# A change to a kernel

A Trainium2 kernel in raw Bass. Each change is traced through the code before it is run; then its result is given, and at the end why.

## The inputs

The reference program's inputs, by name, type and shape:

~~~text
x: float32 [1, 256, 256]
ctx_1024: float32 [1, 4096, 256]
fside_BxSxS2_0: float32 [1, 256, 4096]
mask_BxSxS2_ik1: int32 [1, 256, 4096]
mask_Bx1xS2_bf1: bool [1, 1, 4096]
L0_xattn_wq_k: float32 [256, 256]
L0_xattn_wq_b: float32 [256]
L0_xattn_wk_k: float32 [256, 256]
L0_xattn_wk_b: float32 [256]
L0_xattn_wv_k: float32 [256, 256]
L0_xattn_wv_b: float32 [256]
L0_xattn_wo_k: float32 [256, 256]
L0_xattn_wo_b: float32 [256]
L0_attn_Wq: float32 [256, 256]
L0_attn_Wk: float32 [256, 256]
L0_attn_Wv: float32 [256, 256]
L0_attn_Wo: float32 [256, 256]
L0_ffn_router_w: float32 [256, 8]
L0_ffn_router_b: float32 [8]
L0_ffn_expert_w: float32 [8, 256, 256]
L0_ffn_expert_b: float32 [8, 256]
L1_xattn_wq_kernel: float32 [256, 256]
L1_xattn_wq_bias: float32 [256]
L1_xattn_wk_kernel: float32 [256, 256]
L1_xattn_wk_bias: float32 [256]
L1_xattn_wv_kernel: float32 [256, 256]
L1_xattn_wv_bias: float32 [256]
L1_xattn_wo_kernel: float32 [256, 256]
L1_xattn_wo_bias: float32 [256]
L1_attn_g: float32 [1, 1, 256]
L1_attn_b: float32 [1, 1, 256]
L1_attn_w_qkv: float32 [256, 3072]
L1_attn_w_out: float32 [1024, 256]
L1_attn_b_out: float32 [256]
L1_ffn_Wg: float32 [8, 256]
L1_ffn_W1: float32 [8, 512, 256]
L1_ffn_W2: float32 [8, 256, 512]
L1_ffn_W3: float32 [8, 512, 256]
L2_xattn_Wk: float32 [256, 256]
L2_xattn_bk: float32 [256]
L2_xattn_Wv: float32 [256, 256]
L2_xattn_bv: float32 [256]
L2_xattn_Wq: float32 [256, 256]
L2_xattn_bq: float32 [256]
L2_xattn_Wo: float32 [256, 256]
L2_xattn_bo: float32 [256]
L2_attn_W1: float32 [256, 256]
L2_attn_b1: float32 [256]
L2_attn_W2: float32 [256, 256]
L2_attn_b2: float32 [256]
L2_attn_W3: float32 [256, 256]
L2_attn_b3: float32 [256]
L2_attn_W4: float32 [256, 256]
L2_attn_b4: float32 [256]
L2_ffn_Wg: float32 [8, 256, 256]
L2_ffn_Wu: float32 [8, 256, 256]
L2_ffn_Wd: float32 [8, 256, 256]
L2_ffn_Wr: float32 [256, 8]
L2_ffn_temperature: float32 [1]
L3_xattn_Wq: float32 [256, 256]
L3_xattn_bq: float32 [256]
L3_xattn_Wk: float32 [256, 256]
L3_xattn_bk: float32 [256]
L3_xattn_Wv: float32 [256, 256]
L3_xattn_bv: float32 [256]
L3_xattn_Wo: float32 [256, 256]
L3_xattn_bo: float32 [256]
L3_attn_gamma: float32 [256]
L3_attn_beta: float32 [256]
L3_attn_Wg: float32 [256, 256]
L3_attn_bg: float32 [256]
L3_attn_Wc: float32 [256, 256]
L3_attn_bc: float32 [256]
L3_ffn_w1: float32 [256, 1024]
L3_ffn_b1: float32 [1024]
L3_ffn_w2: float32 [1024, 256]
L3_ffn_b2: float32 [256]
~~~

## The kernel

This version passes the check below. Parts that the changes do not touch are left out, as marked.

~~~python
import math
from contextlib import ExitStack
import concourse.bass as bass
from concourse import mybir
F32 = mybir.dt.float32
BF16 = mybir.dt.bfloat16
I32 = mybir.dt.int32
U32 = mybir.dt.uint32
U8 = mybir.dt.uint8
ALU = mybir.AluOpType
ACT = mybir.ActivationFunctionType
AX = mybir.AxisListType
P = 128
D = 256
NT = 256
QT = NT // P
CT = D // P
KEYS = 4096
KT = KEYS // P
H = 16
HD = D // H
LAYERS = 4
CHUNK = 512
NCHUNK = KEYS // CHUNK
GROUP = 4
# ... lines 26 to 37 stand in the diff
class Sems:
    def __init__(self, nc, ctx, prefix):
        self.nc, self.prefix, self.made = nc, prefix, {}
        ctx.callback(self.clear)
    def clear(self):
        for sem in self.made.values():
# ... lines 44 to 49 left out
class Chain:
    def __init__(self, eng, sem):
        self.eng, self.sem, self.n = eng, sem, 0
    def __call__(self, ins):
        self.n += 1
        ins.then_inc(self.sem, 1)
        self.eng.wait_ge(self.sem, self.n)
def wait_apart(eng, sem, value, least):
    value = value if isinstance(value, int) else eng.to_reg(value)
    eng.wait_ge(sem, least)
    eng.wait_ge(sem, value)
class Core:
    pass
def norm_dve(c, dve, S, src, dst, n=0):
    for t in range(QT):
        dve.bn_stats(c.stats[:, t, :], src[:, t, :]).then_inc(S("norm_stats"), 1)
# ... lines 66 to 69 left out
    dve.tensor_scalar(c.var[:, :], c.moments[:, :, 1], EPS, None, ALU.add).then_inc(S("norm_var"), 1)
    dve.wait_ge(S("norm_rstd"), n + 1)
    for t in range(QT):
        dve.tensor_scalar(dst[:, t, :], src[:, t, :], c.moments[:, t, 0:1], c.rstd[:, t:t + 1],
                          ALU.subtract, ALU.mult).then_inc(S("norm_done"), 1)
def norm_pool(c, pool, S, n=0):
    pool.wait_ge(S("norm_var"), n + 1)
    pool.tensor_tensor(c.rstd[:, :], c.var[:, :], c.minus_half[:, :], ALU.pow).then_inc(S("norm_rstd"), 1)
# ... lines 78 to 91 left out
def add_stream_dve(c, dve, S, bank):
    dve.tensor_tensor(c.x[:, :, :], c.ps[:, bank, :].rearrange("p (t d) -> p t d", t=QT), c.x[:, :, :],
                      ALU.add).then_inc(S("x_added"), 1)
    dve.wait_ge(S("x_added"), 1)
def constants(c):
    nc = c.nc
    with ExitStack() as ctx:
        S = Sems(nc, ctx, "const")
        block = ctx.enter_context(nc.Block())
        @block.sync
        def _(sp):
            sp.dma_start(c.x[:, :, :], c.a["x"].rearrange("(t p) d -> p t d", p=P)).then_inc(S("loaded"), 16)
            sp.dma_start(c.rows[:, :, :], c.a["rows"]).then_inc(S("loaded"), 16)
            sp.dma_start(c.wq[:, :, :], c.a["wq4"][0, :, :].rearrange("(t p) n -> p t n", p=P)).then_inc(S("loaded"), 16)
# ... lines 106 to 115 stand in the diff
            for g in range(4):
                pool.affine_select(out=c.fold[:, :], in_=c.fold[:, :], compare_op=ALU.not_equal, fill=1.0,
                                   base=-32 * g, pattern=[[-1, 32]], channel_multiplier=1).then_inc(S("placed"), 1)
                pool.wait_ge(S("placed"), 3 + g)
            for at in (0, 2 * P):
                pool.affine_select(out=c.tri[:, at:at + P], in_=c.tri[:, at:at + P], compare_op=ALU.is_ge, fill=0.0,
                                   base=0, pattern=[[1, P]], channel_multiplier=-1).then_inc(S("placed"), 1)
            pool.memset(c.den16[:, HD:HD + 1], 1.0).then_inc(S("placed"), 1)
# ... lines 124 to 127 left out
def project_context(c):
    nc = c.nc
# ... lines 130 to 136 stand in the diff
        ctxT = sb("ctxT", [P, CT, KEYS], F32)
        wk = sb("wk", [P, CT, D], F32)
# ... lines 139 to 141 left out
        kp = sb("kp", [P, 4, 3, CHUNK], BF16)
# ... lines 143 to 145 left out
        block = ctx.enter_context(nc.Block())
# ... lines 147 to 158 left out
        def _(sp):
# ... lines 160 to 162 left out
            for j, (src, _) in enumerate(masks):
# ... lines 164 to 168 left out
                sp.dma_start(dst, src).then_inc(S(f"mask_loaded{j % 2}"), 16)
            sp.dma_start(c.gT[:, :, :], c.a["gT"].rearrange("(k p) q -> p k q", p=P)).then_inc(S("g_loaded"), 16)
            for n in range(4):
                sp.sem_inc(S(f"k_stored{n}"), 16)
            for n in range(2):
                sp.sem_inc(S(f"v_stored{n}"), 16)
            with sp.Fori(0, LAYERS) as l:
                for n in range(NK):
                    sp.wait_ge(S("k_split"), NK * l + n + 1 + PRIMED)
                    for part in range(3):
                        sp.dma_start(c.kparts[bass.ds(l, 1), part, (n // NCHUNK) * P:(n // NCHUNK + 1) * P,
                                              (n % NCHUNK) * CHUNK:(n % NCHUNK + 1) * CHUNK]
                                     .rearrange("o p k -> (o p) k"), kp[:, n % 4, part, :]).then_inc(S(f"k_stored{n % 4}"), 16)
                for n in range(NV):
                    sp.wait_ge(S("v_staged"), KT * l + VB * (n + 1) + PRIMED)
                    sp.dma_start(vout[bass.ds(l, 1), :, :, n * VB:(n + 1) * VB, :].rearrange("o p h k e -> (o p) h k e"),
                                 vst[:, n % 2, :, :, :]).then_inc(S(f"v_stored{n % 2}"), 16)
            for n in range(4):
                sp.wait_ge(S(f"k_stored{n}"), 48 * (NK // 4) * LAYERS + 16)
            for n in range(2):
                sp.wait_ge(S(f"v_stored{n}"), 16 * (NV // 2) * LAYERS + 16)
            sp.wait_ge(S("g_loaded"), 16)
        @block.tensor
        def _(pe):
            for j in range(NCHUNK):
                pe.wait_ge(S(f"ctx_loaded{j}"), 16)
            pe.sem_inc(S("k_psum"), PRIMED)
            with pe.Fori(0, LAYERS) as l:
# ... lines 197 to 205 left out
                for k in range(KT):
                    if k >= 2:
                        pe.wait_ge(S("v_staged"), KT * l + k - 1 + PRIMED)
# ... lines 209 to 213 left out
        def _(act):
            with act.Fori(0, LAYERS) as l:
                act.wait_ge(S("k_psum"), NK * l + PRIMED)
# ... lines 217 to 221 left out
                act.wait_ge(S("v_staged"), KT * l + PRIMED)
                act.dma_start(wv[:, :, :], c.a["wv4"][bass.ds(l, 1), :, :].rearrange("o (t p) n -> p (o t) n", p=P))\
                   .then_inc(S("wv_loaded"), 16)
                act.dma_start(bv[:, :], c.a["bv4"][bass.ds(l, 1), :].to_broadcast((P, D))).then_inc(S("wv_loaded"), 16)
                act.wait_ge(S("wk_loaded"), 32 * l + 32)
                for n in range(NK):
                    act.wait_ge(S("k_psum"), NK * l + n + 1 + PRIMED)
# ... lines 229 to 232 left out
        def _(dve):
            dve.sem_inc(S("k_rest"), 2)
            dve.sem_inc(S("v_staged"), PRIMED)
            for j, (_, dst) in enumerate(masks):
                dve.wait_ge(S(f"mask_loaded{j % 2}"), 16 * (j // 2 + 1))
                src = raw[:, j % 2, :]
                if len(dst.shape) == 3:
                    src = src.rearrange("p (k q) -> p k q", q=NT)
                dve.tensor_scalar(dst, src, -1.0, -NEG, ALU.add, ALU.mult).then_inc(S("mask_made"), 1)
            with dve.Fori(0, LAYERS) as l:
                dve.wait_ge(S("wk_loaded"), 32 * l + 32)
                for n in range(NK):
                    dve.wait_ge(S("k_first"), NK * l + n + 1)
                    dve.wait_ge(S("k_split"), NK * l + max(n - 1, 0) + PRIMED)
                    dve.scalar_tensor_tensor(out=rest[:, n % 2, :], in0=c.ps[:, n % 2, :],
                                             scalar=bk[:, n // NCHUNK:n // NCHUNK + 1], in1=kp[:, n % 4, 0, :],
                                             op0=ALU.add, op1=ALU.subtract).then_inc(S("k_rest"), 1)
                dve.wait_ge(S("wv_loaded"), 32 * l + 32)
                for k in range(KT):
                    dve.wait_ge(S("v_psum"), KT * l + k + 1)
                    if k % VB == 0:
                        dve.wait_ge(S(f"v_stored{(k // VB) % 2}"), 16 * (NV // 2) * l + 16 * (k // VB // 2) + 16)
                    dve.tensor_tensor(vst[:, (k // VB) % 2, :, k % VB, :],
                                      c.ps[:, 2 + k % 2, 0:D].rearrange("p (h e) -> p h e", h=H),
                                      bv[:, :].rearrange("p (h e) -> p h e", h=H), ALU.add).then_inc(S("v_staged"), 1)
        @block.gpsimd
        def _(pool):
            pool.sem_inc(S("k_split"), PRIMED)
            with pool.Fori(0, LAYERS) as l:
                for n in range(NK):
                    wait_apart(pool, S("k_rest"), NK * l + n + 3, 2)
                    pool.tensor_copy(kp[:, n % 4, 1, :], rest[:, n % 2, :]).then_inc(S("k_second"), 1)
# ... lines 265 to 270 stand in the diff
        S = Sems(nc, ctx, f"q{l}")
        sb = lambda name, shape, dt: ctx.enter_context(nc.sbuf_tensor(f"{name}_q{l}", shape, dt))
# ... lines 273 to 278 stand in the diff
            norm_dve(c, dve, S, c.x, c.xn)
            link = Chain(dve, S("q_step"))
            dve.wait_ge(S("q_scaled"), 1)
            link(dve.tensor_copy(qp[:, 0, :], qf[:, :]))
            link(dve.tensor_tensor(rest[:, 0, :], qf[:, :], qp[:, 0, :], ALU.subtract))
            link(dve.tensor_copy(qp[:, 1, :], rest[:, 0, :]))
            dve.tensor_tensor(qp[:, 2, :], rest[:, 0, :], qp[:, 1, :], ALU.subtract).then_inc(S("q_split"), 1)
# ... lines 286 to 291 stand in the diff
            turn_pe(c, pe, S, c.xn, 0, "x_turned")
            pe.wait_ge(S("xT_ready"), 1)
# ... lines 294 to 301 left out
        def _(act):
            act.wait_ge(S("x_turned"), 1)
            act.activation(c.xT[:, :, :], c.ps[:, 0, :].rearrange("p (t n) -> p t n", t=CT), ACT.Copy)\
               .then_inc(S("xT_ready"), 1)
            act.wait_ge(S("q_psum"), 1)
# ... lines 307 to 331 stand in the diff
        mrest = sb("mrest", [1, 2, NT], F32)
# ... lines 333 to 340 stand in the diff
        st_bank = [c.ps[:, 2:4, :].rearrange("p b n -> p (b n)"), c.ps[:, 4:6, :].rearrange("p b n -> p (b n)")]
# ... lines 342 to 378 stand in the diff
            sp.dma_start(c.wo[:, :, :], c.a["wo4"][l, :, :].rearrange("(t p) n -> p t n", p=P)).then_inc(S("weights"), 16)
            if l + 1 < LAYERS:
                sp.dma_start(c.wq[:, :, :], c.a["wq4"][l + 1, :, :].rearrange("(t p) n -> p t n", p=P))\
                  .then_inc(S("weights"), 16)
# ... lines 383 to 392 stand in the diff
                pe.matmul(s_bank[chunk % 2], qop[0:r_first, u, t * P:(t + 1) * P],
                          kop[0:r_first, u, j * CHUNK:(j + 1) * CHUNK], start=True, stop=True).then_inc(S("s_psum"), 1)
            def by_keys(n, u, g):
                pe.wait_ge(S("exp_done"), n + 1)
                for j in range(GROUP):
                    k = g * GROUP + j
                    out = st_bank[g % 2][:, j * NT:(j + 1) * NT]
                    ins = pe.matmul(out, kop[0:R_ALL, u, k * P:(k + 1) * P], qop[0:R_ALL, u, :],
                                    start=(j % 2 == 0), stop=(not by_query and j % 2 == 1))
                    if by_query and j % 2 == 1:
# ... lines 403 to 411 stand in the diff
                        pe.matmul(acc_bank[32 * j:32 * j + 32, h2 * NT:(h2 + 1) * NT], c.den16[:, :],
                                  prob[:, g % NP, j * NT:(j + 1) * NT], start=(g == 0), stop=False,
                                  skip_group_check=True)
# ... lines 415 to 426 stand in the diff
                    ins = pe.matmul(mrow_out[:, t * P:(t + 1) * P], nmax[:, h2, t:t + 1], c.ident[:, :],
                                    start=True, stop=True)
                ins.then_inc(S("max_turned"), 1)
# ... lines 430 to 474 stand in the diff
                act.wait_ge(S("max_turned"), h + 1)
                act.wait_ge(S("max_split"), h - 1 + PRIMED)
                act.activation(mrow[:, h2, :], mrow_out, ACT.Copy).then_inc(S("max_row"), 1)
# ... lines 478 to 484 stand in the diff
                    for g in range(NGROUP):
                        n = NGROUP * h + g
# ... lines 487 to 504 stand in the diff
                t, j = chunk // NCHUNK, chunk % NCHUNK
                if not by_query:
                    dve.wait_ge(S("s_psum"), n + 1)
                if by_query:
                    wait_apart(dve, S("s_psum"), n + 1, 1)
                    dve.wait_ge(S("s_read"), n + 1)
                    dve.tensor_tensor_reduce(out=dump[:, chunk % 2, :], in0=s_bank[chunk % 2],
# ... lines 512 to 517 left out
            def row_max(h, h2):
                dve.wait_ge(S("s_read"), SC * h + SC + 2)
                if not isinstance(h, int) or h >= 2:
                    dve.wait_ge(S("max_turned"), h - 1)
                dve.tensor_reduce(nmax[:, h2, :], best[:, h2, :].rearrange("p (t j) -> p t j", t=QT), AX.X, ALU.max,
# ... lines 523 to 530 stand in the diff
                folded = fold_out.rearrange("p (t e) -> p t e", t=QT)
                dve.wait_ge(S("folded"), h + 1)
                dve.reciprocal(rden[:, :], folded[:, :, HD]).then_inc(S("den_inverted"), 1)
                dve.wait_ge(S("den_inverted"), h + 1)
# ... lines 535 to 541 stand in the diff
                    for g in range(NGROUP):
                        if not (last and u >= 2):
                            for i in range(2):
                                chunk_max(SC * (h + 2) + 2 * g + i, h2, 2 * g + i)
                            if g == NGROUP - 1:
# ... lines 547 to 567 stand in the diff
                wait_apart(pool, S("max_row"), h + 1, 1)
                pool.tensor_copy(mpart[:, h2, 0, :], mrow[:, h2, :]).then_inc(S("max_step"), 1)
                pool.wait_ge(S("max_step"), 3 * h + 1)
                pool.tensor_tensor(mrest[:, h2, :], mrow[:, h2, :], mpart[:, h2, 0, :], ALU.subtract)\
                    .then_inc(S("max_step"), 1)
                wait_apart(pool, S("max_step"), 3 * h + 2, 1)
                pool.tensor_copy(mpart[:, h2, 1, :], mrest[:, h2, :]).then_inc(S("max_step"), 1)
# ... lines 575 to 586 stand in the diff
            pool.wait_ge(S("values_cleared"), 1)
# ... lines 588 to 598 stand in the diff
                        if u == 0:
                            pool.wait_ge(S("max_placed3"), 16 * t + 16)
                        else:
                            pool.wait_ge(S(f"max_placed{u - 1}"), 16 * t + 16)
# ... lines 603 to 617 stand in the diff
            pe.wait_ge(S("attT_ready"), 1)
            by_tokens_pe(c, pe, [c.ps[:, 1, t * D:(t + 1) * D] for t in range(QT)], c.xT, c.wo[:, :, :],
                         c.row(f"bo{l}")).then_inc(S("out_psum"), 1)
        @block.scalar
        def _(act):
            act.wait_ge(S("att_turned"), 1)
            act.activation(c.xT[:, :, :], c.ps[:, 0, :].rearrange("p (t n) -> p t n", t=CT), ACT.Copy)\
               .then_inc(S("attT_ready"), 1)
        @block.vector
        def _(dve):
            dve.wait_ge(S("out_psum"), 1)
            add_stream_dve(c, dve, S, 1)
def turn_act(c, act, S, bank=0, n=0):
# ... lines 631 to 643 left out
def taylor(c):
    nc = c.nc
    G = H // 4
    with ExitStack() as ctx:
        S = Sems(nc, ctx, "taylor")
        sb = lambda name, shape, dt: ctx.enter_context(nc.sbuf_tensor(f"t_{name}", shape, dt))
# ... lines 650 to 655 left out
        vop = sb("vop", [P, QT, H, 32], F32)
# ... lines 657 to 660 left out
        block = ctx.enter_context(nc.Block())
        @block.sync
        def _(sp):
            for tile, name in ((wq, "t_wq"), (wk, "t_wk"), (wv, "t_wv"), (wo, "t_wo")):
                sp.dma_start(tile[:, :, :], tiles(c.a[name])).then_inc(S("weights"), 16)
            sp.wait_ge(S("weights"), 64)
        @block.gpsimd
        def _(pool):
            norm_pool(c, pool, S)
            pool.memset(vop[:, :, :, HD:32], 0.0).then_inc(S("vop_zero"), 1)
            pool.wait_ge(S("vop_zero"), 1)
            pool.memset(vop[:, :, :, HD:HD + 1], 1.0).then_inc(S("vop_ones"), 1)
        @block.tensor
        def _(pe):
# ... lines 675 to 686 left out
            def scores(g):
                for j in range(4):
# ... lines 689 to 691 left out
                    rows = slice(32 * j, 32 * j + HD)
# ... lines 693 to 695 left out
            def values(g):
                if g >= 2:
                    pe.wait_ge(S("acc_read"), g - 1)
                for j in range(4):
                    n = 4 * g + j
                    pe.wait_ge(S("weighted"), n + 1)
# ... lines 702 to 704 left out
                ins.then_inc(S("pv_psum"), 1)
# ... lines 706 to 726 left out
        def sums(act, g):
            act.wait_ge(S("pv_psum"), g + 1)
            if g >= 2:
                act.wait_ge(S("turned_back"), g - 1)
            act.activation(acc[:, g % 2, :], c.ps[:, 6 + g % 2, 0:NT], ACT.Copy).then_inc(S("acc_read"), 1)
        @block.scalar
        def _(act):
# ... lines 734 to 737 left out
            act.activation(vop[:, :, :, 0:HD].rearrange("p t h e -> p (t h) e"),
                           c.ps[:, 5, :].rearrange("p (n e) -> p n e", e=HD), ACT.Copy).then_inc(S("v_ready"), 1)
            for g in range(G):
                for j in range(4):
                    n = 4 * g + j
                    act.wait_ge(S("s_psum"), n + 1)
                    if n >= 4:
                        act.wait_ge(S("weighted"), n - 3)
# ... lines 746 to 752 left out
        def _(dve):
# ... lines 754 to 757 left out
            def normalise(g):
                dve.wait_ge(S("turned_back"), g + 1)
                folded = c.ps[:, 5, 0:QT * P].rearrange("p (t j e) -> p t j e", t=QT, j=4)
                link(dve.tensor_scalar(den[:, :, :], folded[:, :, :, HD], 1e-12, None, ALU.add))
                link(dve.reciprocal(den[:, :, :], den[:, :, :]))
                dve.tensor_tensor(c.att[:, :, 64 * g:64 * g + 64].rearrange("p t (j e) -> p t j e", j=4),
                                  folded[:, :, :, 0:HD], den[:, :, :].unsqueeze(3).to_broadcast((P, QT, 4, HD)),
                                  ALU.mult).then_inc(S("normalised"), 1)
            for g in range(G):
                for j in range(4):
                    n = 4 * g + j
                    dve.wait_ge(S("squared"), n + 1)
                    if n >= 8:
                        dve.wait_ge(S("pv_psum"), g - 1)
                    dve.scalar_tensor_tensor(out=weight[:, n % 8, :], in0=square[:, j, :], scalar=1.0,
                                             in1=c.tri[:, :], op0=ALU.add, op1=ALU.mult).then_inc(S("weighted"), 1)
# ... lines 774 to 782 left out
        S = Sems(nc, ctx, "first")
        sb = lambda name, shape, dt: ctx.enter_context(nc.sbuf_tensor(f"f_{name}", shape, dt))
# ... lines 785 to 797 left out
        block = ctx.enter_context(nc.Block())
        @block.sync
        def _(sp):
            sp.dma_start(router[:, :, :], tiles(c.a["f_router"])).then_inc(S("router"), 16)
            sp.dma_start(router_b[:, :], c.a["f_router_b"]).then_inc(S("router"), 16)
            sp.dma_start(bias[:, :, :], c.a["f_bias"]).then_inc(S("router"), 16)
            for e in range(E):
                sp.dma_start(w[:, e, :, :], tiles(c.a["f_w"][e, :, :])).then_inc(S(f"expert{e}"), 16)
        @block.gpsimd
        def _(pool):
            norm_pool(c, pool, S)
# ... lines 809 to 822 left out
        def _(act):
            turn_act(c, act, S)
            act.wait_ge(S("top_found"), 1)
            for t in range(QT):
                act.activation(ex[:, t, :], logits[:, t, :], ACT.Exp, bias=ntop[:, t:t + 1],
                               accum_out=total[:, t:t + 1]).then_inc(S("exp_done"), 1)
# ... lines 829 to 854 left out
def frames(c):
    nc = c.nc
    HN, DH, FR = 16, 64, 64
    INNER = HN * DH
    M = INNER // P
    with ExitStack() as ctx:
        S = Sems(nc, ctx, "frames")
        sb = lambda name, shape, dt: ctx.enter_context(nc.sbuf_tensor(f"m_{name}", shape, dt))
# ... lines 863 to 879 left out
        block = ctx.enter_context(nc.Block())
        cols = [slice(0, P), slice(P, 3 * P)]
        @block.sync
        def _(sp):
            sp.dma_start(gb[:, 0, :], c.a["m_g"].to_broadcast((P, D))).then_inc(S("scales"), 16)
            sp.dma_start(gb[:, 1, :], c.a["m_b"].to_broadcast((P, D))).then_inc(S("scales"), 16)
            for k in range(3):
                sp.dma_start(w[:, k, :, :], tiles(c.a["m_w"])[:, :, k * INNER:(k + 1) * INNER]).then_inc(S(f"w{k}"), 16)
            sp.dma_start(wo[:, :, :], tiles(c.a["m_wo"])).then_inc(S("wo"), 16)
            sp.dma_start(bo[:, :], c.a["m_bo"]).then_inc(S("wo"), 16)
        @block.gpsimd
        def _(pool):
            norm_pool(c, pool, S)
            pool.memset(mask[:, :], 0.0).then_inc(S("mask"), 1)
            pool.wait_ge(S("mask"), 1)
            pool.memset(mask[0:FR, FR:2 * FR], NEG).then_inc(S("mask"), 1)
            pool.memset(mask[0:FR, P + 3 * FR:P + 4 * FR], NEG).then_inc(S("mask"), 1)
            norm_pool(c, pool, S, 1)
        @block.tensor
        def _(pe):
# ... lines 900 to 937 left out
            def values(h):
# ... lines 939 to 944 left out
                hs = slice(h * DH, (h + 1) * DH)
# ... lines 946 to 1067 left out
def experts_dve(c, dve, S, HT, silu, share):
    HB = HT // 2
    def add(e):
# ... lines 1071 to 1101 left out
        S = Sems(nc, ctx, "choose")
        sb = lambda name, shape, dt: ctx.enter_context(nc.sbuf_tensor(f"e_{name}", shape, dt))
# ... lines 1104 to 1120 left out
        block = ctx.enter_context(nc.Block())
        @block.sync
        def _(sp):
            sp.dma_start(router[:, :, :], tiles(c.a["e_router"])).then_inc(S("router"), 16)
            load_experts(c, sp, S, "e", w1, w3, w2)
        @block.gpsimd
        def _(pool):
            norm_pool(c, pool, S)
# ... lines 1129 to 1143 left out
        def _(act):
            turn_act(c, act, S)
            act.wait_ge(S("top_found"), 1)
            act.activation(ex[:, :], score[:, :], ACT.Exp, bias=ntop[:, :]).then_inc(S("exp_done"), 1)
            experts_act(c, act, S, HT, silu)
# ... lines 1149 to 1173 left out
        S = Sems(nc, ctx, "plain")
        sb = lambda name, shape, dt: ctx.enter_context(nc.sbuf_tensor(f"s_{name}", shape, dt))
# ... lines 1176 to 1185 left out
        block = ctx.enter_context(nc.Block())
        @block.sync
        def _(sp):
            sp.dma_start(b[:, :, :], c.a["s_b"]).then_inc(S("weights"), 16)
            for k in range(4):
                sp.dma_start(w[:, k, :, :], tiles(c.a["s_w"][k, :, :])).then_inc(S("weights"), 16)
        @block.gpsimd
        def _(pool):
            norm_pool(c, pool, S)
# ... lines 1195 to 1256 left out
def zone_experts(c):
# ... lines 1258 to 1262 left out
    with ExitStack() as ctx:
        S = Sems(nc, ctx, "zone")
        sb = lambda name, shape, dt: ctx.enter_context(nc.sbuf_tensor(f"z_{name}", shape, dt))
# ... lines 1266 to 1282 left out
        block = ctx.enter_context(nc.Block())
        @block.sync
        def _(sp):
            sp.dma_start(router[:, :, :], tiles(c.a["z_router"])).then_inc(S("router"), 16)
            sp.dma_start(temp[:, :], c.a["z_temp"].to_broadcast((P, 1))).then_inc(S("router"), 16)
            load_experts(c, sp, S, "z", w1, w3, w2)
        @block.gpsimd
        def _(pool):
            norm_pool(c, pool, S)
        @block.tensor
        def _(pe):
            pe.wait_ge(S("norm_done"), QT)
            turn_pe(c, pe, S, c.xn, 0, "turned")
            pe.wait_ge(S("xT_ready"), 1)
            pe.wait_ge(S("router"), 32)
            by_tokens_pe(c, pe, [c.ps[:, 7, t * E:(t + 1) * E] for t in range(QT)], c.xT, router, None)\
                .then_inc(S("logits"), 1)
            experts_pe(c, pe, S, w1, w3, w2, HT)
# ... lines 1301 to 1351 left out
def recurrence(c):
    nc = c.nc
    with ExitStack() as ctx:
        S = Sems(nc, ctx, "gru")
        sb = lambda name, shape, dt: ctx.enter_context(nc.sbuf_tensor(f"r_{name}", shape, dt))
# ... lines 1357 to 1363 left out
        block = ctx.enter_context(nc.Block())
        @block.sync
        def _(sp):
            sp.dma_start(gb[:, 0, :], c.a["r_g"].to_broadcast((P, D))).then_inc(S("scales"), 16)
            sp.dma_start(gb[:, 1, :], c.a["r_b"].to_broadcast((P, D))).then_inc(S("scales"), 16)
            sp.dma_start(b[:, :, :], c.a["r_bias"]).then_inc(S("weights"), 16)
            for k in range(2):
                sp.dma_start(w[:, k, :, :], tiles(c.a["r_w"][k, :, :])).then_inc(S("weights"), 16)
        @block.gpsimd
        def _(pool):
            norm_pool(c, pool, S)
            norm_pool(c, pool, S, 1)
# ... lines 1376 to 1389 left out
        def _(act):
            turn_act(c, act, S)
            act.wait_ge(S("z_psum"), 1)
            act.activation(z[:, :, :], c.ps[:, 1, :].rearrange("p (m n) -> p m n", n=NT), ACT.Sigmoid)\
               .then_inc(S("z_ready"), 1)
        @block.vector
        def _(dve):
# ... lines 1397 to 1400 left out
            dve.tensor_tensor(c.x[:, :, :], c.x[:, :, :], c.xn[:, :, :], ALU.add).then_inc(S("norm_added"), 1)
            dve.wait_ge(S("z_ready"), 1)
            dve.tensor_scalar(keep[:, :, :], z[:, :, :], -1.0, 1.0, ALU.mult, ALU.add).then_inc(S("gates"), 1)
# ... lines 1404 to 1418 left out
        S = Sems(nc, ctx, "ffn")
        sb = lambda name, shape, dt: ctx.enter_context(nc.sbuf_tensor(f"g_{name}", shape, dt))
# ... lines 1421 to 1425 left out
        block = ctx.enter_context(nc.Block())
        @block.sync
        def _(sp):
            sp.dma_start(b1[:, :], c.a["g_b1"]).then_inc(S("w1"), 16)
            sp.dma_start(w1[:, :, :], tiles(c.a["g_w1"])).then_inc(S("w1"), 16)
            sp.dma_start(b2[:, :], c.a["g_b2"]).then_inc(S("w2"), 16)
            sp.dma_start(w2[:, :, :], tiles(c.a["g_w2"])).then_inc(S("w2"), 16)
        @block.gpsimd
        def _(pool):
            norm_pool(c, pool, S)
# ... lines 1436 to 1450 left out
        def _(act):
            turn_act(c, act, S)
            for m in range(HT):
                act.wait_ge(S("h_psum"), m + 1)
                act.activation(hT[:, m, :], c.ps[:, 1 + m % 6, 0:NT], ACT.Gelu, bias=b1[:, m:m + 1])\
                   .then_inc(S("gelu_done"), 1)
        @block.vector
        def _(dve):
            norm_dve(c, dve, S, c.x, c.xn)
            dve.wait_ge(S("out_psum"), 1)
            add_stream_dve(c, dve, S, 7)
def program(nc, a, out, steps=None):
    ctx = ExitStack()
    with ctx:
        c = Core()
        c.nc, c.a = nc, a
        sb = lambda name, shape, dt: ctx.enter_context(nc.sbuf_tensor(name, shape, dt))
# ... lines 1468 to 1472 left out
        c.rows = sb("rows", [1, len(ROWS), D], F32)
# ... lines 1474 to 1478 left out
        c.fold = sb("fold", [P, 32], F32)
# ... lines 1480 to 1487 left out
        c.var = sb("var", [P, QT], F32)
        c.rstd = sb("rstd", [P, QT], F32)
# ... lines 1490 to 1495 stand in the diff
            sb = lambda name, shape, dt: masks.enter_context(nc.sbuf_tensor(name, shape, dt))
            c.neg_q = sb("neg_q", [P, QT, KEYS], BF16)
            c.neg_k = sb("neg_k", [P, KT, NT], BF16)
            with nc.sbuf_tensor("gT", [P, KT, NT], F32) as c.gT:
# ... lines 1500 to 1520 left out
        S = Sems(nc, ctx, "end")
        block = ctx.enter_context(nc.Block())
        @block.sync
        def _(sp):
            sp.dma_start(out.rearrange("(t p) d -> p t d", p=P), c.x[:, :, :]).then_inc(S("stored"), 16)
            sp.wait_ge(S("stored"), 16)
# ... lines 1527 to 1539 left out
def lay_out(inputs, np):
# ... lines 1541 to 1582 left out
    rows = [i[n] for n in bias["q"] + bias["o"]]
    out["rows"] = np.stack(rows)[None]
    return out
~~~

## The check

Each version is built for the chip and then run in the instruction-level simulator with its race detector on. The run must end, and the outputs must be finite and agree with the reference within bounds. A version can fail by a data race, a semaphore race, a deadlock, NaN or inf, wrong values, a read of memory that it has not written, or a refusal by the build. The simulator fills memory that was never written with NaN and refuses most reads of bytes that still belong to an earlier tile.

## Change 1, to the kernel above

~~~diff
--- before.py
+++ after.py
@@ -26,12 +26,15 @@
 NGROUP = KT // GROUP
 UNROLL = 4
 NP = 4
+LAG = 2
 Q_SCALE = float(HD) ** -0.5
+KEYED = 2
 PRIMED = 1
 NEG = -(2.0 ** 100)
 E = 8
 EPS = 1e-5
-PAIRS = [(0, 0), (0, 1), (1, 0), (1, 1), (2, 0), (2, 1), (0, 2)]
+PARTS_BESIDE = [3, 2, 2]
+PAIRS = [(k, q) for k, n in enumerate(PARTS_BESIDE) for q in range(n)]
 R_MASK = len(PAIRS) * HD
 R_MAX = R_MASK + 1
 R_ALL = R_MAX + 3
@@ -106,10 +109,12 @@
             sp.wait_ge(S("loaded"), 48)
         @block.gpsimd
         def _(pool):
+            pool.memset(c.ops.kop[96:P, :, :], 1.0).then_inc(S("kop_ones"), 1)
             for k, (tile, value) in enumerate([(c.ident, 0.0), (c.identb, 0.0), (c.fold, 0.0), (c.ones, 1.0),
                                                (c.minus_half, -0.5), (c.tri, 0.5), (c.den16, 0.0)]):
                 pool.memset(tile[:, :], value).then_inc(S("filled"), 1)
             pool.wait_ge(S("filled"), 7)
+            pool.wait_ge(S("kop_ones"), 1)
             for tile in (c.ident, c.identb):
                 pool.affine_select(out=tile[:, :], in_=tile[:, :], compare_op=ALU.not_equal, fill=1.0, base=0,
                                    pattern=[[-1, P]], channel_multiplier=1).then_inc(S("placed"), 1)
@@ -130,7 +135,7 @@
     NK = CT * NCHUNK
     VB = 8
     NV = KT // VB
-    PIECE = 2048
+    PIECE = 1024
     with ExitStack() as ctx:
         S = Sems(nc, ctx, "kv")
         sb = lambda name, shape, dt: ctx.enter_context(nc.sbuf_tensor(name, shape, dt))
@@ -265,6 +270,24 @@
                     pool.wait_ge(S("k_second"), NK * l + n + 1)
                     pool.tensor_tensor(kp[:, n % 4, 2, :], rest[:, n % 2, :], kp[:, n % 4, 1, :], ALU.subtract)\
                         .then_inc(S("k_split"), 1)
+class Operands:
+    def __init__(self, c, ctx):
+        self.c = c
+        self.kop = ctx.enter_context(c.nc.sbuf_tensor("kop", [P, UNROLL, KEYS], BF16))
+        self.vraw = ctx.enter_context(c.nc.sbuf_tensor("vraw", [P, UNROLL, KT * HD], F32))
+        self.S = Sems(c.nc, ctx, "ops")
+    def load(self, eng, l, h, u):
+        at = 0
+        for part, n in enumerate(PARTS_BESIDE):
+            src = self.c.kparts[l, part, :, :].rearrange("(h x) k -> h x k", h=H)[bass.ds(h, 1), :, :]
+            eng.dma_start(self.kop[at:at + n * HD, u, :], src.to_broadcast((n, HD, KEYS)))\
+               .then_inc(self.S(f"k_loaded{u}"), 16)
+            at += n * HD
+        src = self.c.vals[l, :, :].rearrange("p (h n) -> p h n", h=H)[:, bass.ds(h, 1), :]
+        eng.dma_start(self.vraw[:, u, :], src.rearrange("p o n -> p (o n)")).then_inc(self.S(f"v_loaded{u}"), 16)
+    def load_first(self, eng, l):
+        for u in range(UNROLL):
+            self.load(eng, l, u, u)
 def queries(c, l):
     nc = c.nc
     with ExitStack() as ctx:
@@ -273,6 +296,8 @@
         qf = sb("qf", [P, CT * NT], F32)
         rest = sb("qrest", [P, 2, CT * NT], F32)
         qp = sb("qp", [P, 3, CT * NT], BF16)
+        raw8 = sb("raw8", [1, KEYS], U8) if l == KEYED else None
+        neg_row = sb("neg_row", [1, KEYS], BF16) if l == KEYED else None
         block = ctx.enter_context(nc.Block())
         @block.vector
         def _(dve):
@@ -286,6 +311,10 @@
         @block.gpsimd
         def _(pool):
             norm_pool(c, pool, S)
+            if l == KEYED:
+                pool.wait_ge(S("keymask_loaded"), 16)
+                pool.wait_ge(S("norm_rstd"), 1)
+                pool.tensor_scalar(neg_row[:, :], raw8[:, :], -1.0, -NEG, ALU.add, ALU.mult).then_inc(S("neg_made"), 1)
         @block.tensor
         def _(pe):
             pe.wait_ge(S("norm_done"), QT)
@@ -307,25 +336,32 @@
             act.mul(qf[:, :], c.ps[:, 1, :], Q_SCALE).then_inc(S("q_scaled"), 1)
         @block.sync
         def _(sp):
+            if l == KEYED:
+                sp.dma_start(raw8[:, :], c.a["mask_keys"]).then_inc(S("keymask_loaded"), 16)
+            if l == 0:
+                c.ops.load_first(sp, 0)
             sp.wait_ge(S("q_split"), 1)
             for part in range(3):
                 sp.dma_start(c.qparts[part, :, :].rearrange("(t p) q -> p t q", p=P),
                              qp[:, part, :].rearrange("p (t q) -> p t q", t=CT)).then_inc(S("q_stored"), 16)
+            if l == KEYED:
+                sp.wait_ge(S("neg_made"), 1)
+                sp.dma_start(c.ops.kop[R_MASK:R_MASK + 1, :, :],
+                             neg_row[0:1, :].unsqueeze(1).to_broadcast((1, UNROLL, KEYS))).then_inc(S("mask_placed"), 16)
+                sp.wait_ge(S("mask_placed"), 16)
             sp.wait_ge(S("q_stored"), 48)
 def attend(c, l, by_query, weighted):
     nc = c.nc
     TURNS = H // UNROLL
     SC = QT * NCHUNK
-    KEYED = not by_query and l == 2
+    ops, kop, vraw = c.ops, c.ops.kop, c.ops.vraw
     with ExitStack() as ctx:
         S = Sems(nc, ctx, f"att{l}")
         sb = lambda name, shape, dt: ctx.enter_context(nc.sbuf_tensor(f"{name}_a{l}", shape, dt))
-        kop = sb("kop", [P, UNROLL, KEYS], BF16)
         qop = sb("qop", [P, UNROLL, NT], BF16)
-        vall = sb("vall", [P, H, KT * HD], F32)
         vop = sb("vop", [P, 2, KT, 32], F32)
         prob = sb("prob", [P, NP, GROUP * NT], F32)
-        used = sb("used", [P, 2, GROUP * NT], F32) if weighted else prob
+        used = sb("used", [P, NP, GROUP * NT], F32) if weighted else prob
         best = sb("best", [P, 2, SC], F32)
         nmax = sb("nmax", [P, 2, QT], F32)
         mrow = sb("mrow", [1, 2, NT], F32)
@@ -333,8 +369,6 @@
         mpart = sb("mpart", [1, 2, 3, NT], BF16)
         acc = sb("acc", [P, 2, NT], F32)
         rden = sb("rden", [P, QT], F32)
-        raw8 = sb("raw8", [1, KEYS], U8) if KEYED else None
-        neg_row = sb("neg_row", [1, KEYS], BF16) if KEYED else None
         dump = sb("dump", [P, 2, CHUNK], BF16) if by_query else None
         block = ctx.enter_context(nc.Block())
         s_bank = [c.ps[:, 0, :], c.ps[:, 1, :]]
@@ -342,37 +376,30 @@
         acc_bank = c.ps[:, 6, :]
         fold_out = c.ps[:, 7, 0:QT * 32]
         mrow_out = c.ps[0:1, 7, 256:256 + NT]
-        kp = c.kparts[l, :, :, :].rearrange("s (h e) k -> s h e k", h=H)
-        qp = c.qparts.rearrange("s (h e) q -> s h e q", h=H)
-        r_first = R_MASK + 1 if KEYED else R_MASK
+        qp = c.qparts.rearrange("s (h x) q -> s h x q", h=H)
+        r_first = R_MASK + 1 if l == KEYED else R_MASK
         @block.sync
         def _(sp):
-            def operands(h, u):
-                hs = bass.ds(h, 1)
-                for b, (k_part, q_part) in enumerate(PAIRS):
-                    rows = slice(b * HD, (b + 1) * HD)
-                    sp.dma_start(kop[rows, u, :], kp[k_part, hs, :, :].rearrange("o e k -> (o e) k"))\
-                      .then_inc(S(f"operands{u}"), 16)
-                    sp.dma_start(qop[rows, u, :], qp[q_part, hs, :, :].rearrange("o e q -> (o e) q"))\
-                      .then_inc(S(f"operands{u}"), 16)
+            def load_q(h, u):
+                at = 0
+                for n in PARTS_BESIDE:
+                    sp.dma_start(qop[at:at + n * HD, u, :],
+                                 qp[0:n, bass.ds(h, 1), :, :].rearrange("s o x q -> s (o x) q"))\
+                      .then_inc(S(f"q_loaded{u}"), 16)
+                    at += n * HD
             def maximum(h, u):
                 sp.wait_ge(S("max_split"), h + 1 + PRIMED)
                 sp.dma_start(qop[R_MAX:R_MAX + 3, u, :], mpart[0:1, u % 2, :, :]).then_inc(S(f"max_placed{u}"), 16)
-            if KEYED:
-                sp.dma_start(raw8[:, :], c.a["mask_keys"]).then_inc(S("keymask_loaded"), 16)
-            sp.wait_ge(S("ones_set"), 2)
-            sp.dma_start(vall[:, :, :], c.vals[l, :, :].rearrange("p (h n) -> p h n", h=H)).then_inc(S("values"), 16)
+            sp.wait_ge(S("qop_set"), 1)
             for u in range(UNROLL):
-                if KEYED:
-                    sp.wait_ge(S("neg_made"), 1)
-                    sp.dma_start(kop[R_MASK:R_MASK + 1, u, :], neg_row[0:1, :]).then_inc(S(f"operands{u}"), 16)
-                operands(u, u)
+                load_q(u, u)
             maximum(0, 0)
             maximum(1, 1)
             with sp.Fori(0, TURNS - 1) as t:
                 for u in range(UNROLL):
                     wait_apart(sp, S("st_psum"), NGROUP * UNROLL * t + NGROUP * (u + 1), 1)
-                    operands(UNROLL * t + u + UNROLL, u)
+                    load_q(UNROLL * t + u + UNROLL, u)
+                    ops.load(sp, l, UNROLL * t + u + UNROLL, u)
                     maximum(UNROLL * t + u + 2, (u + 2) % UNROLL)
             maximum(H - 2, (H - 2) % UNROLL)
             maximum(H - 1, (H - 1) % UNROLL)
@@ -383,10 +410,11 @@
             sp.wait_ge(S("weights"), 32 if l + 1 < LAYERS else 16)
             for u in range(UNROLL):
                 sp.wait_ge(S(f"max_placed{u}"), 16 * TURNS + 16 * (u == 3))
-        def loaded(eng, u, t):
-            eng.wait_ge(S(f"operands{u}"), 16 * KEYED + 32 * len(PAIRS) * t + 32 * len(PAIRS))
         @block.tensor
         def _(pe):
+            def loaded(u, t):
+                pe.wait_ge(ops.S(f"k_loaded{u}"), 48 * t + 48 * (TURNS * l + 1))
+                pe.wait_ge(S(f"q_loaded{u}"), 48 * t + 48)
             def by_queries(n, u, chunk):
                 pe.wait_ge(S("s_read"), n + 1)
                 t, j = chunk // NCHUNK, chunk % NCHUNK
@@ -403,9 +431,10 @@
                         ins = pe.matmul(st_bank[g % 2][:, (j - 1) * NT:(j + 1) * NT], c.identb[:, :],
                                         c.neg_k[:, k - 1:k + 1, :], start=False, stop=True)
                 ins.then_inc(S("st_psum"), 1)
-            def values(n, h2, g, h=None):
+            def values(h, h2, g):
+                n = NGROUP * h + g
                 pe.wait_ge(S("exp_done"), n + 3)
-                if h is not None:
+                if g == 0:
                     pe.wait_ge(S("acc_read"), h + PRIMED)
                 if weighted:
                     for j in range(GROUP):
@@ -415,12 +444,12 @@
                     pe.wait_ge(S("weighted"), n + 1)
                 for j in range(GROUP):
                     ins = pe.matmul(acc_bank[32 * j:32 * j + 32, h2 * NT:(h2 + 1) * NT],
-                                    vop[:, h2, g * GROUP + j, :], used[:, g % (2 if weighted else NP), j * NT:(j + 1) * NT],
+                                    vop[:, h2, g * GROUP + j, :], used[:, g % NP, j * NT:(j + 1) * NT],
                                     start=(g == 0 and not weighted), stop=(g == NGROUP - 1), skip_group_check=True)
                 ins.then_inc(S("pv_psum"), 1)
             def turn_max(h, h2, folded):
-                if folded is not None:
-                    pe.wait_ge(S("head_done"), folded + PRIMED)
+                if not isinstance(folded, int) or folded > 0:
+                    pe.wait_ge(S("head_done"), folded)
                 pe.wait_ge(S("max_found"), h + 1)
                 pe.wait_ge(S("max_row"), h)
                 for t in range(QT):
@@ -430,45 +459,50 @@
             def fold(h, h2, rows):
                 pe.wait_ge(S("max_row"), rows)
                 pe.wait_ge(S("acc_read"), h + 1 + PRIMED)
-                pe.wait_ge(S("head_done"), h + PRIMED)
+                if not isinstance(h, int) or h > 0:
+                    pe.wait_ge(S("head_done"), h)
                 for t in range(QT):
                     ins = pe.matmul(fold_out[:, t * 32:(t + 1) * 32], acc[:, h2, t * P:(t + 1) * P], c.fold[:, :],
                                     start=True, stop=True)
                 ins.then_inc(S("folded"), 1)
-            def turn(t, last):
+            def turn(t, first=False, last=False):
                 for u in range(UNROLL):
                     h = UNROLL * t + u
                     h2, u2 = u % 2, (u + 2) % UNROLL
+                    ahead = not (last and u >= 2)
                     pe.wait_ge(S(f"max_placed{u}"), 16 * t + 16 + 16 * (u == 3))
-                    if not (last and u >= 2):
-                        loaded(pe, u2, t + (u + 2) // UNROLL)
+                    if ahead:
+                        loaded(u2, t + (u + 2) // UNROLL)
                     pe.wait_ge(S("v_filled"), h + 1)
                     for g in range(NGROUP):
-                        n = NGROUP * h + g
-                        by_keys(n, u, g)
-                        if g > 0:
-                            values(n - 1, h2, g - 1, h if g == 1 else None)
-                        elif u > 0:
-                            values(n - 1, 1 - h2, NGROUP - 1)
-                        if not (last and u >= 2):
+                        by_keys(NGROUP * h + g, u, g)
+                        if g < LAG and not (first and u == 0):
+                            values(h - 1, 1 - h2, NGROUP - LAG + g)
+                        if g > LAG:
+                            values(h, h2, g - LAG)
+                        if ahead:
                             for i in range(2):
                                 by_queries(SC * (h + 2) + 2 * g + i, u2, 2 * g + i)
+                        if g == LAG:
+                            values(h, h2, 0)
                         if g == 1 and not (last and u == 3):
-                            turn_max(h + 1, 1 - h2, h if u == 0 else h - 1)
-                        if g == 3 and u > 0:
+                            turn_max(h + 1, 1 - h2, h - 1)
+                        if g == 4 and not (first and u == 0):
                             fold(h - 1, 1 - h2, H if last and u == 3 else h + 2)
-                values(NGROUP * (UNROLL * t + UNROLL) - 1, 1, NGROUP - 1)
-                fold(UNROLL * t + UNROLL - 1, 1, H if last else UNROLL * (t + 1) + 1)
             pe.wait_ge(S("values_cleared"), 1)
             for h in range(2):
-                loaded(pe, h, 0)
+                loaded(h, 0)
                 for chunk in range(SC):
                     by_queries(SC * h + chunk, h, chunk)
-                if h == 1:
-                    turn_max(0, 0, None)
-            with pe.Fori(0, TURNS - 1) as t:
-                turn(t, False)
-            turn(TURNS - 1, True)
+                    if h == 1 and chunk == 3:
+                        turn_max(0, 0, 0)
+            turn(0, first=True)
+            with pe.Fori(1, TURNS - 1) as t:
+                turn(t)
+            turn(TURNS - 1, last=True)
+            for g in range(NGROUP - LAG, NGROUP):
+                values(H - 1, 1, g)
+            fold(H - 1, 1, H)
         @block.scalar
         def _(act):
             def row(h, h2):
@@ -478,7 +512,7 @@
             def sums(h, h2):
                 act.wait_ge(S("pv_psum"), NGROUP * h + NGROUP + NP)
                 act.activation(acc[:, h2, :], acc_bank[:, h2 * NT:(h2 + 1) * NT], ACT.Copy).then_inc(S("acc_read"), 1)
-            def turn(t, last):
+            def turn(t, first=False, last=False):
                 for u in range(UNROLL):
                     h = UNROLL * t + u
                     h2 = u % 2
@@ -487,18 +521,19 @@
                         act.wait_ge(S("st_psum"), n + 1)
                         act.wait_ge(S("pv_psum"), n + 1)
                         act.activation(prob[:, g % NP, :], st_bank[g % 2], ACT.Exp).then_inc(S("exp_done"), 1)
-                        if g == 0 and u > 0:
+                        if g == LAG - 1 and not (first and u == 0):
                             sums(h - 1, 1 - h2)
                         if g == 2 and not (last and u == 3):
                             row(h + 1, 1 - h2)
-                sums(UNROLL * t + UNROLL - 1, 1)
             act.sem_inc(S("exp_done"), 2)
             act.sem_inc(S("acc_read"), PRIMED)
             act.wait_ge(S("max_turned"), 1)
             act.activation(mrow[:, 0, :], mrow_out, ACT.Copy).then_inc(S("max_row"), 1)
-            with act.Fori(0, TURNS - 1) as t:
-                turn(t, False)
-            turn(TURNS - 1, True)
+            turn(0, first=True)
+            with act.Fori(1, TURNS - 1) as t:
+                turn(t)
+            turn(TURNS - 1, last=True)
+            sums(H - 1, 1)
         @block.vector
         def _(dve):
             def chunk_max(n, h2, chunk):
@@ -523,8 +558,8 @@
                                   negate=True).then_inc(S("max_found"), 1)
             def weigh(n, g):
                 dve.wait_ge(S("exp_done"), n + 3)
-                dve.wait_ge(S("pv_psum"), n + 3)
-                dve.tensor_tensor(used[:, g % 2, :], prob[:, g % NP, :],
+                dve.wait_ge(S("pv_psum"), n + 1)
+                dve.tensor_tensor(used[:, g % NP, :], prob[:, g % NP, :],
                                   c.gT[:, g * GROUP:(g + 1) * GROUP, :].rearrange("p k q -> p (k q)"), ALU.mult)\
                    .then_inc(S("weighted"), 1)
             def normalise(h):
@@ -535,7 +570,7 @@
                 dve.tensor_tensor(c.att[:, :, bass.ds(HD * h, HD)], folded[:, :, 0:HD],
                                   rden[:, :].unsqueeze(2).to_broadcast((P, QT, HD)), ALU.mult)\
                    .then_inc(S("head_done"), 1)
-            def turn(t, last):
+            def turn(t, first=False, last=False):
                 for u in range(UNROLL):
                     h = UNROLL * t + u
                     h2 = u % 2
@@ -547,21 +582,18 @@
                                 row_max(h + 2, h2)
                         if weighted:
                             weigh(NGROUP * h + g, g)
-                        if g == 5 and u > 0:
+                        if g == 5 and not (first and u == 0):
                             normalise(h - 1)
-                normalise(UNROLL * t + UNROLL - 1)
-            if KEYED:
-                dve.wait_ge(S("keymask_loaded"), 16)
-                dve.tensor_scalar(neg_row[:, :], raw8[:, :], -1.0, -NEG, ALU.add, ALU.mult).then_inc(S("neg_made"), 1)
             dve.sem_inc(S("s_read"), 2)
-            dve.sem_inc(S("head_done"), PRIMED)
             for h in range(2):
                 for chunk in range(SC):
                     chunk_max(SC * h + chunk, h, chunk)
                 row_max(h, h)
-            with dve.Fori(0, TURNS - 1) as t:
-                turn(t, False)
-            turn(TURNS - 1, True)
+            turn(0, first=True)
+            with dve.Fori(1, TURNS - 1) as t:
+                turn(t)
+            turn(TURNS - 1, last=True)
+            normalise(H - 1)
         @block.gpsimd
         def _(pool):
             def split(h, h2):
@@ -575,12 +607,12 @@
                 pool.wait_ge(S("max_step"), 3 * h + 3)
                 pool.tensor_tensor(mpart[:, h2, 2, :], mrest[:, h2, :], mpart[:, h2, 1, :], ALU.subtract)\
                     .then_inc(S("max_split"), 1)
-            def fill(h, h2):
-                pool.tensor_copy(vop[:, h2, :, 0:HD], vall[:, bass.ds(h, 1), :].rearrange("p o (k e) -> p (o k) e", e=HD))\
+            def fill(h, h2, u, t):
+                wait_apart(pool, ops.S(f"v_loaded{u}"), 16 * t + 16 * (TURNS * l + 1), 16)
+                pool.tensor_copy(vop[:, h2, :, 0:HD], vraw[:, u, :].rearrange("p (k e) -> p k e", e=HD))\
                     .then_inc(S("v_filled"), 1)
-            pool.memset(kop[96:P, :, :], 1.0).then_inc(S("ones_set"), 1)
-            pool.memset(qop[96:P, :, :], 1.0 if KEYED else 0.0).then_inc(S("ones_set"), 1)
-            pool.wait_ge(S("ones_set"), 2)
+            pool.memset(qop[96:P, :, :], 1.0 if l == KEYED else 0.0).then_inc(S("qop_set"), 1)
+            pool.wait_ge(S("qop_set"), 1)
             pool.memset(vop[:, :, :, HD:32], 0.0).then_inc(S("vop_zero"), 1)
             pool.wait_ge(S("vop_zero"), 1)
             pool.memset(vop[:, :, :, HD:HD + 1], 0.0 if weighted else 1.0).then_inc(S("values_cleared"), 1)
@@ -588,11 +620,10 @@
             pool.sem_inc(S("pv_psum"), NP)
             pool.sem_inc(S("max_split"), PRIMED)
             pool.sem_inc(S("max_placed3"), 16)
-            pool.wait_ge(S("values"), 16)
-            fill(0, 0)
-            fill(1, 1)
+            fill(0, 0, 0, 0)
+            fill(1, 1, 1, 0)
             split(0, 0)
-            def turn(t, last):
+            def turn(t, first=False, last=False):
                 for u in range(UNROLL):
                     h = UNROLL * t + u
                     if not (last and u == 3):
@@ -603,15 +634,20 @@
                         split(h + 1, 1 - u % 2)
                     if not (last and u >= 2):
                         wait_apart(pool, S("pv_psum"), NGROUP * h + NGROUP + NP, NP)
-                        fill(h + 2, u % 2)
-            with pool.Fori(0, TURNS - 1) as t:
-                turn(t, False)
-            turn(TURNS - 1, True)
+                        fill(h + 2, u % 2, (u + 2) % UNROLL, t + (u + 2) // UNROLL)
+            turn(0, first=True)
+            with pool.Fori(1, TURNS - 1) as t:
+                turn(t)
+            turn(TURNS - 1, last=True)
 def project_out(c, l):
     nc = c.nc
     with ExitStack() as ctx:
         S = Sems(nc, ctx, f"o{l}")
         block = ctx.enter_context(nc.Block())
+        @block.sync
+        def _(sp):
+            if l + 1 < LAYERS:
+                c.ops.load_first(sp, l + 1)
         @block.tensor
         def _(pe):
             turn_pe(c, pe, S, c.att, 0, "att_turned")
@@ -1490,6 +1526,7 @@
         c.kparts = nc.dram_tensor("kparts", (LAYERS, 3, D, KEYS), BF16).ap()
         c.qparts = nc.dram_tensor("qparts", (3, D, NT), BF16).ap()
         c.vals = nc.dram_tensor("vals", (LAYERS, P, KT * D), F32).ap()
+        c.ops = Operands(c, ctx)
         constants(c)
         steps = 12 if steps is None else steps
         with ExitStack() as masks:
~~~

### Trace

1. The hunks, in order.
- Constants: `LAG = 2`, `KEYED = 2`; `PAIRS` built from `PARTS_BESIDE`. `R_MASK` stays 112, `R_MAX` 113, `R_ALL` 116.
- `constants`: `kop[96:P]` set to 1.0 once; `kop_ones`.
- `PIECE` 2048 to 1024.
- `Operands`: program-long `kop` (32 KiB a partition), `vraw` (8 KiB), `k_loaded{u}`, `v_loaded{u}`.
- `queries`: `raw8`, `neg_row`, key mask made on GpSimd and placed in `kop` row 112; `load_first` for layer 0.
- `attend`: `vall` gone, `used` has 4 slots; `load_q`, `q_loaded{u}`, `qop_set`.
- PE: `values` two groups late, `head_done` unprimed, `fold` at g=4, first turn peeled; banks 6, 7.
- ACT, DVE, GpSimd: peeled turns, `sums` at g=1, new `weigh` wait, `fill` from `vraw`.
- `project_out`: `load_first(l + 1)`. `program`: `Operands` built before `constants`.

2. Do the row blocks pair as before? `kop` rows 0-47 hold k0 three times, 48-79 k1 twice, 80-111 k2 twice. `load_q` writes q0,q1,q2, then q0,q1, then q0,q1. These are the same seven products. Each key source is (1,16,4096) broadcast to (n,16,4096), equal in count to the n·16 destination rows. The Trainium skill, "DMA: Bandwidth & Descriptors", allows a repeating source and forbids only a repeating destination; it also says an outer dim of 3 limits the engines while the full increment stays 16. How the builder matches a 3-D source with a 2-D destination is not printed.

3. Who writes `kop` rows 112-115? The memset in `constants`, waited by `kop_ones` inside that block. Layers 0 and 1 multiply row 112 (1.0) by `qop` 0.0. Layer 2 gets the mask: `keymask_loaded` 16, `neg_made` 1, DMA, `mask_placed` 16, all inside `queries(2)`. Loads possibly in flight from `project_out(1)` touch rows 0-111 only. In layer 3 the stale mask stays: −2^100 × 0.0 is zero, and `r_first` is 112, so `by_queries` skips it. The GpSimd `tensor_scalar` has SBUF operands only and follows `norm_rstd` ≥ 1; on uint8 input there the Trainium skill does not say.

4. Load counts. Each slot gets four loads a layer, `load_first` plus three loop trips, 48 on `k_loaded` and 16 on `v_loaded` each. The wait `48 * t + 48 * (TURNS * l + 1)` gives 48 at l=0,t=0; 288 at l=1,t=1 (sixth load); 768 at l=3,t=3 (sixteenth). `fill` waits 16, 96, 256 at the same points. Head 4 comes from u=2,t=0 as slot 0, trip `t + 1`, its second load. Every wait is a full total.

5. Can a reload overrun a reader, or fill a count early? SP loads head h+4 after `st_psum` ≥ 8(h+1), the last `by_keys` of head h. The Trainium skill, "TensorE: Matmul & The Clock Gate", states that matmuls end in program order, so the earlier `by_queries` reads of that slot are done too. For `vraw[:, u]`, PE passed `pe.wait_ge(S("v_filled"), h + 1)` before head h's first `by_keys`, so `fill(h)` is complete and GpSimd's `v_loaded` wait is behind it. One load per slot is in flight. `qop_set` orders the memset of rows 96-111 before `load_q`.

6. Removed waits: `values` is replaced by `v_loaded`, the `kop` half of `ones_set` by `kop_ones`, `operands{u}` by `k_loaded` and `q_loaded`. Nothing is left uncovered.

7. `values` order. Head 0 issues groups 0-5 at g=2..7; head 1 issues (0,6), (0,7) at g=0,1, then (1,0) at g=2. The tail issues (15,6), (15,7). `pv_psum` rises in order of n to 4+128=132, the value `sums(15)` waits for. Bank 6: `sums(h-1)` waits 8h+4, all groups of h−1; `values(h, h2, 0)` waits `acc_read` ≥ h+1, that same copy. So `start=True` clears the bank's bits only after the other half is finished and read.

8. `prob` and `used`. Exp n and `weigh(n)` both wait `pv_psum` ≥ n+1, met by `values(n-4)`, the last reader of slot `g % NP`; n=0..3 use the prime of 4. At n=4 the wait is 5, `values(0)`. With weighting, `values(n)` waits `weighted` ≥ n+1, so `prob` is also free of DVE before Exp n+4.

9. Bank 7 with `head_done` unprimed; count m means `normalise(m-1)` is done. At head h, g=1, `turn_max(h+1)` waits h−1, `normalise(h-2)`, the last reader. At g=4 `fold(h-1)` waits `max_row` ≥ h+2, `row(h+1)`. `normalise(h-1)` follows `folded`. For h=0 and h=1, `folded` is −1 and 0 and no fold has happened, so the skip is sound. At h=15, `fold(14)` waits `max_row` 16 and `head_done` 14; the tail `fold(15)` waits `head_done` 15 and `acc_read` 17. All are reached. `acc[:, h2]` is rewritten by `sums(h)` after `pv_psum` from matmuls later than `fold(h-2)`.

10. A cycle? The early `turn_max(0, 0, 0)` at chunk 19 needs `row_max(0)`, which needs chunks 0-15 only. `values(n-2)` needs `weigh(n-2)`, behind `chunk_max` of group g−2, already fed. ACT's `sums(h-1)` after Exp g=1 needs (h−1,7), issued at PE g=1 before `by_keys` g=2. `normalise(h-1)` at DVE g=5 needs the fold at PE g=4, which needs `row(h+1)` at ACT g=2 and `turn_max` at PE g=1. `fill(h+2)` needs head h's last values, issued at head h+1, g=1, while PE asks for it at head h+2. `split(h+2)` follows it and feeds `maximum(h+2)`, also needed at head h+2. Each wait points backwards.

11. Space. `attend` loses 32 KiB (`vall`) and gains 8+8. `project_context` gains the 40 KiB of operands. Printed there: `ctxT` 32, `wk` 2, `kp` 12, `neg_q` 16, `neg_k` 16, `gT` 32, operands 40, together 150 KiB. The Trainium skill, "SBUF — State Buffer", gives about 208 KiB usable. `raw`, `vst`, `rest`, the `masks` list that uses `PIECE`, most persistent tiles and the later stages' tiles are left out, so no total can be formed.

12. The ops semaphores are cleared when the program's `ctx` unwinds, after the final block; their last increments were all waited in layer 3. The body of `clear` is left out.

13. Forecast. No printed line shows a race, a cycle or a wrong value. The open risks are a refusal at build, for space with 40 KiB now permanent or for the broadcast DMA shapes, and neither follows from printed lines. The riskiest new access is SP's reload of `vraw[:, u, :]` against GpSimd's `fill`, closed by `pe.wait_ge(S("v_filled"), h + 1)` ahead of the `st_psum` count SP waits for. The version should pass.

Verdict before the run: it passes the check (chance of passing: 60 in 100).

### Result

The version failed with a data race.

~~~text
RaceCondition: Serialization hazard (Pool instruction with Q7 core 0 writing SBUF partitions 96-111 then Pool instruction with Q7 core 6 writing SBUF partitions 96-111): the earlier instruction is Pool instruction #5 and engine Pool is only synchronized with Pool instructions through #4 when the current instruction issues; two Q7 cores both reading, or both writing, the same 16 SBUF partitions at the same time can corrupt data and hang the Pool engine (seen on trn2 hardware). Make the Pool engine wait for the earlier instruction's completion before it issues the current one.
Earlier instruction:
I-58 :  PL Memset out=[dt.bfloat16@kop_set+1572864:[[16384, 32], [1, 16384]]] mode=Const constant=16256  update:S[const_kop_ones]++1
Current instruction:
I-59 :  PL Memset out=[dt.float32@ident_set:[[128, 128], [1, 128]]] mode=Const constant=0  update:S[const_filled]++1
~~~

## Trying a fix

The message names two memsets in `constants`. The earlier, instruction #5, updates `const_kop_ones`: it fills `c.ops.kop[96:P, :, :]`. A Pool compute instruction counts Q7 cores from its operand's start partition, so core 0 writes partitions 96-111. The current one fills `c.ident` from partition 0, where core 6 has 96-111. Pool is synchronized only through #4, because `pool.wait_ge(S("kop_ones"), 1)` stands after the seven memsets and their `filled` wait. The change added the offset memset, and that late wait set the fault off. Completion of the `kop` memset must be waited for before the first full-partition memset, so the same wait moves up directly behind it. Elsewhere, `attend` already has `pool.wait_ge(S("qop_set"), 1)` directly after its memset of `qop[96:P, :, :]`.

~~~diff
--- before.py
+++ after.py
@@ -111,9 +111,9 @@
         def _(pool):
             pool.memset(c.ops.kop[96:P, :, :], 1.0).then_inc(S("kop_ones"), 1)
+            pool.wait_ge(S("kop_ones"), 1)
             for k, (tile, value) in enumerate([(c.ident, 0.0), (c.identb, 0.0), (c.fold, 0.0), (c.ones, 1.0),
                                                (c.minus_half, -0.5), (c.tri, 0.5), (c.den16, 0.0)]):
                 pool.memset(tile[:, :], value).then_inc(S("filled"), 1)
             pool.wait_ge(S("filled"), 7)
-            pool.wait_ge(S("kop_ones"), 1)
             for tile in (c.ident, c.identb):
                 pool.affine_select(out=tile[:, :], in_=tile[:, :], compare_op=ALU.not_equal, fill=1.0, base=0,
~~~

Pool issues the memset of `ident` only after the `kop` memset has completed, so cores 0 and 6 cannot write partitions 96-111 together. The count stays one increment and one wait, and the memset waits for nothing later, so no cycle arises. No space is added. The first fault came early in the run and may hide a later one, in the reloads of `kop` and `vraw` or the delayed `values`; the printed waits cover these, so a pass is likelier than not. Chance of passing: 78 in 100.

The patched version passed the check.

The run confirms that completion of the `kop` memset before the `ident` memset removes the reported race, and no other fault showed; the patched version was not run on a chip. The patch cures the fault. It gives up only the overlap of the `kop` memset with the constant memsets behind it, and keeps the single fill and the rest of the change. The only other printed GpSimd memset that starts at partition 96, that of `qop` in `attend`, already has its wait directly behind it.

## Why change 1 failed

The deciding rule comes from the message: two Q7 cores must not both read, or both write, the same 16 partitions at once, even in different tensors; it reports corruption and hangs seen on trn2. The Trainium skill, "GPSIMD Engine Reference", states that consecutive Pool instructions are no barrier between cores. Before the change, `attend` filled `kop` beside `qop[96:P]`, with the same start, then waited for `ones_set` 2 before its other Pool work.

The trace in hindsight. Step 3 is true as far as it goes but stopped short: "The memset in `constants`, waited by `kop_ones` inside that block." It asked only whether `kop` is written before it is read, and did not look at the next Pool instruction, which is issued with no wait between.

Step 6 turned that gap into a false claim: "the `kop` half of `ones_set` by `kop_ones`" and "Nothing is left uncovered." The old `ones_set` wait stood directly after the two memsets starting at partition 96, and the new `qop_set` wait keeps that place; the `kop_ones` wait came only behind seven more memsets. That difference was printed and should have raised the question.

Step 13 then said "No printed line shows a race, a cycle or a wrong value", which is false: the unordered Pool memsets are printed in the diff. It ranked build refusal as the open risk and SP's reload of `vraw` as the riskiest new access, and so forecast a pass. The patched version passed with both left as they were. The counts in steps 4, 7 and 11 (288, 768, 132, 150 KiB) recount correctly.

To carry over. When a GpSimd compute instruction is added or moved, compare the start partitions of its operands with those of the GpSimd compute instructions around it. Where different start partitions make two different cores both read, or both write, the same 16 partitions, check that a wait for the earlier instruction's completion stands before the later one, even if they use different tensors.
